# A change to a kernel

A Trainium2 kernel in Tile. Each change is traced through the code before it is run; then its result is given, and at the end why.

## The inputs

From the reference program:

~~~python
kernel_name = 'mk_adj_preln_d2_adj_512_a450c2'
def setup_inputs(seed: int = 0):
    np.random.seed(seed)
    _w = jnp.asarray
    def _rec_inputs():
        import jax
        import jax.numpy as jnp
        _gk = jax.random.key(seed)
        x = -0.0002928 + 1 * jax.random.normal(jax.random.fold_in(_gk, 1), (128, 128, 512), jnp.float32)
        _a = jax.random.bernoulli(jax.random.fold_in(_gk, 2), 0.03125, (128, 128, 128))
        _a = jnp.logical_or(_a, jnp.swapaxes(_a, -1, -2))
        _a = jnp.logical_or(_a, jnp.eye(128, dtype=bool))
        _af = _a.astype(jnp.float32)
        _af = _af * jax.random.uniform(jax.random.fold_in(_gk, 3), (128, 128, 128), jnp.float32, 0.05, 1)
        adj = _af
        _nm = jnp.ones((128, 128), dtype=bool)
        nodemask = jnp.where(_nm, 1.0, 0.0).astype(jnp.float32)
        return x, adj, nodemask
    x, adj, nodemask = _rec_inputs()
    def _L0_gnn_setup():
        import jax, jax.numpy as jnp
        import numpy as np
        B, N, DIN, DOUT, K = (4, 2048, 512, 512, 3)
        key = jax.random.key(seed)
        ks = jax.random.split(key, 8)
        X = jax.random.normal(ks[0], (B, N, DIN), dtype=jnp.float32)
        A = jax.random.uniform(ks[1], (B, N, N), dtype=jnp.float32)
        Wv = jax.random.normal(ks[2], (DIN, DOUT), dtype=jnp.float32) * 0.02
        bv = jax.random.normal(ks[3], (DOUT,), dtype=jnp.float32) * 0.02
        aw = jax.random.normal(ks[4], (2 * DOUT, 1), dtype=jnp.float32) * 0.05
        ab = jax.random.normal(ks[5], (1,), dtype=jnp.float32) * 0.05
        Wk = jax.random.normal(ks[6], (K, DIN, DOUT), dtype=jnp.float32) * 0.02
        bk = jax.random.normal(ks[7], (K, DOUT), dtype=jnp.float32) * 0.02
        return {'X': X, 'A': A, 'Wv': Wv, 'bv': bv, 'aw': aw, 'ab': ab, 'Wk': Wk, 'bk': bk}
    _L0_gnn_all = _L0_gnn_setup()
    _L0_gnn_in = {k: v for k, v in _L0_gnn_all.items() if k in ('Wv', 'bv', 'aw', 'ab', 'Wk', 'bk', )}
    del _L0_gnn_all
    def _L1_gnn_setup():
        import jax, jax.numpy as jnp
        import numpy as np
        B, N, IN_DIM, ATT_DIM = (2, 8192, 512, 512)
        key = jax.random.key(seed)
        k1, k2, k3, k4 = jax.random.split(key, 4)
        X = jax.random.normal(k1, (B, N, IN_DIM), dtype=jnp.float32)
        adj = jax.random.uniform(k2, (B, N, N), dtype=jnp.float32)
        mask = jnp.ones((B, N), dtype=jnp.float32)
        Wqk = jax.random.normal(k3, (IN_DIM, 2 * ATT_DIM), dtype=jnp.float32) / np.sqrt(IN_DIM)
        Wv = jax.random.normal(k4, (IN_DIM, IN_DIM), dtype=jnp.float32) / np.sqrt(IN_DIM)
        return {'X': X, 'adj': adj, 'mask': mask, 'Wqk': Wqk, 'Wv': Wv}
    _L1_gnn_all = _L1_gnn_setup()
    _L1_gnn_in = {k: v for k, v in _L1_gnn_all.items() if k in ('Wqk', 'Wv', )}
    del _L1_gnn_all
    return {
        "x": x,
        "adj": adj,
        "nodemask": nodemask,
        "L0_gnn_Wv": _L0_gnn_in["Wv"],
        "L0_gnn_bv": _L0_gnn_in["bv"],
        "L0_gnn_aw": _L0_gnn_in["aw"],
        "L0_gnn_ab": _L0_gnn_in["ab"],
        "L0_gnn_Wk": _L0_gnn_in["Wk"],
        "L0_gnn_bk": _L0_gnn_in["bk"],
        "L1_gnn_Wqk": _L1_gnn_in["Wqk"],
        "L1_gnn_Wv": _L1_gnn_in["Wv"],
    }
~~~

## The kernel

This version passes the check below.

~~~python
from contextlib import ExitStack
import concourse.bass as bass
import concourse.tile as tile
from concourse import mybir
from concourse.masks import make_identity
from concourse._compat import with_exitstack
FP = mybir.dt.float32
AF = mybir.ActivationFunctionType
OP = mybir.AluOpType
AX = mybir.AxisListType
@with_exitstack
def kernel_body(
    ctx: ExitStack,
    tc: tile.TileContext,
    x: bass.AP,
    adj: bass.AP,
    nodemask: bass.AP,
    wv0: bass.AP,
    bv0: bass.AP,
    aw: bass.AP,
    ab: bass.AP,
    wk: bass.AP,
    bk: bass.AP,
    wqk: bass.AP,
    wv1: bass.AP,
    out: bass.AP,
):
    nc = tc.nc
    B, N, D = x.shape
    K = wk.shape[0]
    P = 128
    DC = D // P
    HC = DC // 2
    HD = D // 2
    G = 2
    S32 = 32
    Q = P // S32
    NP = B // G
    EPS = 1e-5
    assert N == P and B <= P and B % G == 0 and D == 4 * P and K == 3
    const = ctx.enter_context(tc.tile_pool(name="const", bufs=1))
    loads = ctx.enter_context(tc.tile_pool(name="loads", bufs=3))
    front = ctx.enter_context(tc.tile_pool(name="front", bufs=2))
    small = ctx.enter_context(tc.tile_pool(name="small", bufs=3))
    ps_m = ctx.enter_context(tc.tile_pool(name="ps_m", bufs=4, space=bass.MemoryType.PSUM))
    ps_t = ctx.enter_context(tc.tile_pool(name="ps_t", bufs=4, space=bass.MemoryType.PSUM))
    dram = ctx.enter_context(tc.tile_pool(name="dram", bufs=3, space=bass.MemoryType.DRAM))
    setup_ctx = ExitStack()
    setup = setup_ctx.enter_context(tc.tile_pool(name="setup", bufs=1))
    late = {}
    def bcast(ap, offset, n):
        return bass.AP(tensor=ap.tensor, offset=ap.offset + offset, ap=[[0, P], [1, n]])
    xg, ag, agb = {}, {}, {}
    def load(p):
        s = slice(p * G, (p + 1) * G)
        xg[p] = loads.tile([P, G, D], FP, name="xg")
        nc.sync.dma_start(xg[p], x[s].rearrange("b n d -> n b d"))
        ag[p] = loads.tile([P, G, N], FP, name="ag")
        nc.sync.dma_start(ag[p], adj[s].rearrange("b n m -> n b m"))
        agb[p] = loads.tile([P, G, Q, S32], FP, name="agb", bufs=2)
        v = adj[s].rearrange("g (q b) (c i) -> c b (g q) i", b=S32, i=S32)
        for c in range(Q):
            nc.gpsimd.dma_start(agb[p][c * S32:(c + 1) * S32].rearrange("p g q i -> p (g q) i"), v[c])
    nc.scalar.preload_act_table_set("natural_log_exp_and_others")
    load(0)
    e01 = setup.tile([P, HC, 2, HD], FP, name="e01")
    nm = setup.tile([B, N], FP, name="nm")
    ab_bc = setup.tile([P, 1], FP, name="ab_bc")
    wpool = setup_ctx.enter_context(tc.tile_pool(name="wpool", bufs=2))
    uctx = ExitStack()
    upool = uctx.enter_context(tc.tile_pool(name="upool", bufs=2))
    aw_bc = upool.tile([P, 2, D], FP, name="aw_bc", bufs=1)
    nc.sync.dma_start(aw_bc.rearrange("p a d -> p (a d)"), bcast(aw, 0, 2 * D))
    bv_bc = upool.tile([P, D], FP, name="bv_bc", bufs=1)
    ident = const.tile([P, P], FP, name="ident")
    make_identity(nc, ident)
    eps = const.tile([P, 1], FP, name="eps")
    nc.vector.memset(eps, EPS)
    def spread(dst, col):
        nc.tensor.transpose(dst, col.to_broadcast([P, P]), ident)
    def wqk_chunk(a, o):
        w = wpool.tile([P, DC, P], FP, name=f"w{a}")
        at = a * D + o * P
        nc.scalar.dma_start(w, wqk[:, at:at + P].rearrange("(c p) o -> p c o", p=P))
        return w
    wchunks = {o: [wqk_chunk(a, o) for a in range(2)] for o in range(2)}
    u_bc = const.tile([P, 2, D], FP, name="u_bc")
    ucol = small.tile([P, 2, DC], FP, name="ucol", bufs=1)
    ccol = small.tile([P, 2], FP, name="ccol", bufs=1)
    cz = const.tile([P, 1], FP, name="cz")
    maskT = const.tile([P, B], FP, name="maskT")
    wscale = const.tile([P, B], FP, name="wscale")
    def attention_weights():
        for c in range(DC):
            w = upool.tile([P, D], FP, name="wv0_sb")
            nc.sync.dma_start(w, wv0[c * P:(c + 1) * P])
            for a in range(2):
                junk = front.tile([P, D], FP, name="junk", bufs=1)
                nc.vector.scalar_tensor_tensor(junk, w, 1.0, aw_bc[:, a, :], op0=OP.mult,
                                               op1=OP.mult, accum_out=ucol[:, a, c:c + 1])
        nc.sync.dma_start(bv_bc, bcast(bv0, 0, D))
        nc.sync.dma_start(ab_bc, bcast(ab, 0, 1))
        nc.sync.dma_start(nm, nodemask)
        for a in range(2):
            pu = ps_t.tile([P, DC, P], FP, name="pt")
            for c in range(DC):
                spread(pu[:, c, :], ucol[:, a, c:c + 1])
            nc.scalar.copy(u_bc[:, a, :], pu.rearrange("p c i -> p (c i)"))
        for a in range(2):
            junk = front.tile([P, D], FP, name="junk", bufs=1)
            nc.vector.scalar_tensor_tensor(junk, bv_bc, 1.0, aw_bc[:, a, :],
                                           op0=OP.mult, op1=OP.mult, accum_out=ccol[:, a:a + 1])
        nc.vector.tensor_scalar(cz, ccol[:, 0:1], ccol[:, 1:2], ab_bc, op0=OP.add, op1=OP.add)
        pm = ps_t.tile([P, DC, P], FP, name="pt")
        nc.tensor.transpose(pm[:, 0, :B], nm, ident[:B, :B])
        nc.scalar.copy(maskT, pm[:, 0, :B])
        nc.scalar.activation(wscale, maskT, AF.Copy, scale=float(D) ** -0.5)
    def rows(dst, w, kh):
        for c in range(DC):
            at = c * P + kh * HC * S32
            nc.sync.dma_start(dst[c * S32:(c + 1) * S32],
                              w[at:at + HC * S32].rearrange("(f a) o -> a f o", a=S32))
    def block0(pool, name, kh, nh):
        t = pool.tile([P, K, HC, HD], FP, name=name)
        rows(t[:, 0], wk[0, :, nh * HD:(nh + 1) * HD], kh)
        for k in range(1, K):
            src = wk[k, kh * HD:(kh + 1) * HD, nh * HD:(nh + 1) * HD]
            nc.sync.dma_start(t[:, k], src.rearrange("(c p) o -> p c o", p=P))
        return t
    def combine(b11, b12, b21, b22, name, shape):
        t = [const.tile([P] + shape, FP, name=f"{name}{i}") for i in range(1, 5)]
        nc.vector.tensor_sub(t[0], b12, b11)
        nc.vector.tensor_sub(t[1], b22, t[0])
        nc.vector.tensor_sub(t[2], b22, b12)
        nc.vector.tensor_sub(t[3], b21, t[1])
        return dict(zip((5, 6, 7, 4, 1, 2, 3), t + [b11, b21, b22]))
    bsum = const.tile([P, D], FP, name="bsum")
    blocks0, right0 = {}, {}
    def stacked_weights():
        blocks0["b11"] = block0(const, "b11", 0, 0)
        blocks0["b12"] = block0(bpool, "b12", 0, 1)
        blocks0["b22"] = block0(const, "b22", 1, 1)
        blocks0["b21"] = block0(const, "b21", 1, 0)
        nc.sync.dma_start(bsum, bcast(bk, 0, D))
        for k in range(1, K):
            t = bpool.tile([P, D], FP, name="bk_bc")
            nc.sync.dma_start(t, bcast(bk, k * D, D))
            nc.vector.tensor_add(bsum, bsum, t)
    e = {(kh, nh): e01 if (kh, nh) == (0, 1) else
         const.tile([P, HC, 2, HD], FP, name=f"e{kh}{nh}") for kh in range(2) for nh in range(2)}
    right1 = {}
    def score_matrix():
        pm = [ps_m.tile([P, D], FP, name="pm") for _ in range(DC)]
        for o in range(DC):
            ws = wchunks.pop(o)
            wt = []
            for a in range(2):
                p = ps_t.tile([P, DC, P], FP, name="pt")
                for c in range(DC):
                    nc.tensor.transpose(p[:, c, :], ws[a][:, c, :], ident)
                t = wpool.tile([P, D], FP, name=f"wt{a}")
                if a:
                    nc.scalar.copy(t, p.rearrange("p c i -> p (c i)"))
                else:
                    nc.scalar.copy(t.rearrange("p (f c a) -> p f c a", f=Q, c=DC),
                                   p.rearrange("p c (f a) -> p f c a", f=Q))
                wt.append(t)
            if o + 2 < DC:
                wchunks[o + 2] = [wqk_chunk(a, o + 2) for a in range(2)]
            for c in range(DC):
                nc.tensor.matmul(pm[c], wt[0][:, c * P:(c + 1) * P], wt[1],
                                 start=(o == 0), stop=(o == DC - 1))
        for c in range(DC):
            for nh in range(2):
                nc.scalar.copy(e[c // HC, nh][:, c % HC, 0, :], pm[c][:, nh * HD:(nh + 1) * HD])
    def norm_relu(src, name, pool):
        mv = small.tile([P, G, 2], FP, name="mv")
        for j in range(G):
            st = small.tile([P, 6], FP, name="st")
            nc.vector.bn_stats(st, src[:, j, :])
            nc.vector.bn_aggr(mv[:, j, :], st)
        mean, var = mv[:, :, 0], mv[:, :, 1]
        r = small.tile([P, 6, G], FP, name="r")
        nc.scalar.activation(r[:, 0], var, AF.Ln, bias=eps)
        nc.scalar.activation(r[:, 1], r[:, 0], AF.Exp, scale=-0.5)
        nc.vector.tensor_mul(r[:, 2], r[:, 1], r[:, 1])
        nc.vector.scalar_tensor_tensor(r[:, 3], var, EPS, r[:, 2], op0=OP.add, op1=OP.mult)
        nc.vector.tensor_scalar(r[:, 4], r[:, 3], -0.5, 1.5, op0=OP.mult, op1=OP.add)
        rs = small.tile([P, 2, G], FP, name="rs")
        nc.vector.tensor_mul(rs[:, 0], r[:, 1], r[:, 4])
        nc.vector.scalar_tensor_tensor(rs[:, 1], mean, -1.0, rs[:, 0], op0=OP.mult, op1=OP.mult)
        h = pool.tile([P, G, D], FP, name=name)
        for j in range(G):
            nc.scalar.activation(h[:, j, :], src[:, j, :], AF.Relu,
                                 bias=rs[:, 1, j:j + 1], scale=rs[:, 0, j:j + 1])
        return h
    cols = [const.tile([P, S32], FP, name=f"col{i}") for i in range(6)]
    for t in cols:
        nc.gpsimd.memset(t, 0.0)
    H, HV, S, PZ, X, SX, AT, T, TT, X1, H2, X2, SX2 = ({} for _ in range(13))
    def norm0(p):
        if p + 1 < NP and p + 1 not in xg:
            load(p + 1)
        h = H[p] = norm_relu(xg[p], "h", front)
        HV[p] = by_blocks(h)
    def score_sums(p):
        h = H[p]
        s = S[p] = cols[p % 3]
        for j in range(G):
            for a in range(2):
                junk = front.tile([P, D], FP, name="junk", bufs=1)
                nc.vector.scalar_tensor_tensor(junk, h[:, j, :], 1.0, u_bc[:, a, :], op0=OP.mult,
                                               op1=OP.mult, accum_out=s[:, a * G + j:a * G + j + 1])
        PZ[p] = spread_pair(s, "pz", p > 0)
    def by_blocks(h):
        hd = dram.tile([G, P, D], FP, name="hd")
        nc.sync.dma_start(hd.rearrange("g n d -> n g d"), h)
        hv = front.tile([P, G, Q, P], FP, name="hv")
        v = hd.rearrange("g (q b) (c i) -> c b (g q) i", b=S32, i=P)
        for c in range(DC):
            nc.sync.dma_start(hv[c * S32:(c + 1) * S32].rearrange("p g q i -> p (g q) i"), v[c])
        return hv
    def transposed(hv, dst):
        for j in range(G):
            nc.vector.transpose(dst[:, j].rearrange("p f (n b) -> p f n b", n=Q),
                                hv[:, j].rearrange("p n (f a) -> p f n a", f=Q))
    def spread_pair(col, name, by_dma):
        if by_dma:
            t = small.tile([P, S32], FP, name=f"{name}t", bufs=1)
            nc.vector.transpose(t, col)
            d = dram.tile([G, Q, S32], FP, name=f"{name}d")
            for j in range(G):
                nc.gpsimd.dma_start(d[j], t[j::S32])
            dst = front.tile([P, G, N], FP, name=name, bufs=1)
            nc.gpsimd.dma_start(dst.rearrange("p g n -> p (g n)"), bcast(d, 0, G * N))
            return dst
        pz = ps_t.tile([P, DC, P], FP, name="pt")
        for j in range(G):
            spread(pz[:, j, :], col[:, j:j + 1])
        return pz[:, :G]
    def attention(p, room):
        a, s, pz = ag.pop(p), S.pop(p), PZ.pop(p)
        z = room.rearrange("p (g n) -> p g n", g=G)
        for j in range(G):
            nc.vector.tensor_scalar(z[:, j, :], pz[:, j, :], s[:, G + j:G + j + 1], cz, op0=OP.add, op1=OP.add)
        nc.vector.scalar_tensor_tensor(z, z, 0.2, z, op0=OP.mult, op1=OP.max)
        ex = z
        nc.scalar.activation(ex, z, AF.Exp)
        d = small.tile([P, 2, G], FP, name="d")
        for j in range(G):
            nc.vector.scalar_tensor_tensor(ex[:, j, :], ex[:, j, :], 1.0, a[:, j, :], op0=OP.mult,
                                           op1=OP.mult, accum_out=d[:, 0, j:j + 1])
        nc.vector.tensor_scalar(d[:, 0], d[:, 0], 1e-12, None, op0=OP.add)
        nc.vector.reciprocal(d[:, 1], d[:, 0])
        t = T[p] = front.tile([P, G, N], FP, name="t", bufs=1)
        for j in range(G):
            nc.vector.tensor_scalar(t[:, j, :], ex[:, j, :], d[:, 1, j:j + 1], None, op0=OP.mult)
        AT[p] = front.tile([P, G, N], FP, name="aT", bufs=3)
        nc.vector.transpose(AT[p].rearrange("p g n -> p (g n)"),
                            agb.pop(p).rearrange("p g q i -> p (g q i)"))
        for j in range(G):
            b = p * G + j
            nc.scalar.activation(AT[p][:, j, :], AT[p][:, j, :], AF.Copy, scale=maskT[:, b:b + 1])
    def t_transposed(p):
        t, tt = T.pop(p), front.tile([P, G, 2, N], FP, name="tt", bufs=1)
        pt = ps_t.tile([P, DC, P], FP, name="pt")
        for j in range(G):
            nc.tensor.transpose(pt[:, j, :], t[:, j, :], ident)
        nc.scalar.copy(tt[:, :, 0, :], pt[:, :G, :])
        pt = ps_t.tile([P, DC, P], FP, name="pt")
        for j in range(G):
            nc.tensor.matmul(pt[:, j, :], t[:, j, :], tt[:, j, 0, :], start=True, stop=True)
        nc.scalar.copy(tt[:, :, 1, :], pt[:, :G, :])
        TT[p] = tt
    def propagate(p):
        h, tt = H.pop(p), TT.pop(p)
        for j in range(G):
            for kh in range(2):
                pt = ps_t.tile([P, HC, 2, N], FP, name="pt")
                for c in range(HC):
                    at = (kh * HC + c) * P
                    nc.tensor.matmul(pt[:, c].rearrange("p k n -> p (k n)"), h[:, j, at:at + P],
                                     tt[:, j].rearrange("p k n -> p (k n)"), start=True, stop=True)
                nc.scalar.copy(X[p][:, 1:3, j, kh].rearrange("p k c n -> p c k n"), pt)
    def left_sums(a, pool, name, width):
        s = pool.tile([P, 4] + width, FP, name=name, bufs=1)
        nc.vector.tensor_add(s[:, 0], a[1, 0], a[1, 1])
        nc.vector.tensor_sub(s[:, 1], s[:, 0], a[0, 0])
        nc.vector.tensor_sub(s[:, 2], a[0, 0], a[1, 0])
        nc.vector.tensor_sub(s[:, 3], a[0, 1], s[:, 1])
        return dict(zip((5, 6, 7, 3, 1, 2, 4),
                        [s[:, 0], s[:, 1], s[:, 2], s[:, 3], a[0, 0], a[0, 1], a[1, 1]]))
    def products(left, right):
        def product(bank, i, first):
            _, n, m = left[i].shape
            chunks = [(k, c) for k in range(n) for c in range(m // P)]
            for at, (k, c) in enumerate(chunks):
                r = right[i][:, k, c]
                nc.tensor.matmul(bank[:, :r.shape[-1]], left[i][:, k, c * P:(c + 1) * P], r,
                                 start=(first and at == 0), stop=(at == len(chunks) - 1),
                                 skip_group_check=True)
        return product
    def prepare0(p):
        a = {(j, kh): X[p][:, :, j, kh].rearrange("p k c n -> p k (c n)")
             for j in range(G) for kh in range(2)}
        SX[p] = left_sums(a, front, "sx", [K, HD])
    def strassen0(p, steps):
        product = products(SX.pop(p), right0)
        X.pop(p)
        lo, hi = bsum[:, :HD], bsum[:, HD:]
        hb = X1[p] = front.tile([P, G, D], FP, name="x1", bufs=3)
        s = front.tile([P, 4, HD], FP, name="s0", bufs=1)
        ba, bb, bc = (ps_m.tile([P, D], FP, name="pm") for _ in range(3))
        a, b, c = ba[:, :HD], bb[:, :HD], bc[:, :HD]
        product(ba, 1, True)
        nc.vector.tensor_add(s[:, 0], a, hi)
        nc.vector.tensor_add(s[:, 1], a, lo)
        product(bb, 6, True)
        nc.vector.tensor_add(s[:, 2], b, s[:, 1])
        steps[0]()
        product(bc, 7, True)
        steps[1](s[:, 1])
        product(bb, 5, False)
        nc.vector.tensor_add(s[:, 3], b, s[:, 0])
        nc.vector.tensor_add(hb[:, 1, HD:], c, s[:, 3])
        steps[2]()
        end(s[:, 3, :G])
        product(ba, 2, False)
        nc.vector.tensor_add(hb[:, 0, :HD], a, lo)
        product(bb, 3, False)
        nc.vector.tensor_add(hb[:, 0, HD:], b, s[:, 0])
        product(bc, 4, False)
        nc.vector.tensor_add(hb[:, 1, :HD], c, s[:, 2])
        xs = xg.pop(p)
        for j in range(G):
            nc.vector.scalar_tensor_tensor(hb[:, j, :], hb[:, j, :], 0.0, xs[:, j, :],
                                           op0=OP.max, op1=OP.add)
    def strassen1(p, ahead):
        product = products(SX2.pop(p), R1)
        X2.pop(p)
        yv = late["p"].tile([P, G, 2, 2, HD], FP, name="yv")
        o = [[yv[:, j, nh].rearrange("p k d -> p (k d)") for nh in range(2)] for j in range(G)]
        s = late["p"].tile([P, 3, D], FP, name="s1")
        a, b, c = (ps_m.tile([P, D], FP, name="pm") for _ in range(3))
        product(a, 1, True)
        nc.scalar.copy(s[:, 0], a)
        product(b, 6, True)
        nc.vector.tensor_add(s[:, 1], b, s[:, 0])
        product(c, 7, True)
        agg = [aggregate(p, 0)]
        product(b, 5, False)
        nc.vector.tensor_add(s[:, 2], b, s[:, 0])
        nc.vector.tensor_add(o[1][1], c, s[:, 2])
        if ahead < NP:
            score_sums(ahead)
        product(a, 2, False)
        nc.scalar.copy(o[0][0], a)
        agg.append(aggregate(p, 1))
        H2.pop(p), AT.pop(p)
        product(b, 3, False)
        nc.vector.tensor_add(o[0][1], b, s[:, 0])
        product(c, 4, False)
        nc.vector.tensor_add(o[1][0], c, s[:, 1])
        return yv, scores(p, yv, agg)
    def aggregate(p, j):
        pa = ps_t.tile([P, D], FP, name="pt")
        nc.tensor.matmul(pa, AT[p][:, j, :], H2[p][:, j, :], start=True, stop=True)
        return pa
    def scores(p, yv, agg):
        w = cols[3 + p % 3]
        for j in range(G):
            junk = front.tile([P, D], FP, name="junk", bufs=1)
            b = p * G + j
            nc.vector.scalar_tensor_tensor(
                junk.rearrange("p (k d) -> p k d", k=2), agg[j].rearrange("p (k d) -> p k d", k=2),
                wscale[:, b:b + 1], yv[:, j, :, 0, :], op0=OP.mult, op1=OP.mult,
                accum_out=w[:, j:j + 1])
        return w
    def finish(peak, p, yv, ws, pw):
        w = ws[:, :6 * G].rearrange("p (k g) -> p k g", g=G)
        nc.vector.tensor_reduce(peak, pw, AX.X, OP.max, negate=True)
        for j in range(G):
            ej = front.tile([P, N], FP, name="ej")
            nc.scalar.activation(ej, pw[:, j, :], AF.Exp, bias=peak[:, j:j + 1],
                                 accum_out=w[:, 2, j:j + 1])
        nc.vector.tensor_add(w[:, 3], w[:, 0], peak)
        nc.scalar.activation(w[:, 4], w[:, 3], AF.Exp)
        nc.vector.reciprocal(w[:, 5], w[:, 2])
        nc.vector.tensor_mul(w[:, 3], w[:, 4], w[:, 5])
        x1 = X1.pop(p)
        for j in range(G):
            o = x1[:, j, :].rearrange("p (k d) -> p k d", k=2)
            nc.vector.scalar_tensor_tensor(o, yv[:, j, :, 1, :], w[:, 3, j:j + 1], o,
                                           op0=OP.mult, op1=OP.add)
        nc.sync.dma_start(out[p * G:(p + 1) * G].rearrange("b n d -> n b d"), x1)
    def begin(p):
        X[p] = front.tile([P, K, G, 2, HC, N], FP, name="x")
        transposed(HV.pop(p), X[p][:, 0].rearrange("p j h c n -> p j (h c) n"))
    norm0(0)
    attention_weights()
    score_sums(0)
    attention(0, front.tile([P, D], FP, name="junk", bufs=1)[:, :G * N])
    uctx.close()
    bpool = setup_ctx.enter_context(tc.tile_pool(name="bpool", bufs=1))
    score_matrix()
    stacked_weights()
    t_transposed(0)
    begin(0)
    propagate(0)
    prepare0(0)
    right0.update(combine(name="t", shape=[K, HC, HD], **blocks0))
    norm0(1)
    score_sums(1)
    for kh in range(2):
        for nh in range(2):
            rows(e[kh, nh][:, :, 1, :], wv1[:, nh * HD:(nh + 1) * HD], kh)
    R1 = None
    ends = []
    def end(peak=None):
        while ends:
            finish(small.tile([P, G], FP, name="peak") if peak is None else peak, *ends.pop())
    for p in range(NP + 1):
        if p < NP:
            if p + 1 < NP:
                n = p + 1
                steps = (lambda: begin(n), lambda room: attention(n, room), lambda: t_transposed(n))
            else:
                steps = (lambda *_: None,) * 3
            strassen0(p, steps)
            if p + 1 < NP:
                propagate(p + 1)
        else:
            end()
        if p == 0:
            right1.update(combine(e[0, 0], e[0, 1], e[1, 0], e[1, 1], "f", [HC, 2, HD]))
            setup_ctx.close()
            R1 = {i: t.rearrange("p (s c) k o -> p s c (k o)", s=1) for i, t in right1.items()}
            late["p"] = ctx.enter_context(tc.tile_pool(name="late", bufs=1))
        if p < NP:
            H2[p] = norm_relu(X1[p], "h2", late["p"])
            hv2 = by_blocks(H2[p])
        if p + 2 < NP:
            norm0(p + 2)
        if p > 0:
            yv, w = strassen1(p - 1, p + 2)
        elif p + 2 < NP:
            score_sums(p + 2)
        if p + 1 < NP:
            prepare0(p + 1)
        if p > 0:
            ends.append((p - 1, yv, w, spread_pair(w, "pw", p < NP)))
        if p < NP:
            X2[p] = late["p"].tile([P, G, 2, HC, N], FP, name="x2")
            transposed(hv2, X2[p].rearrange("p j h c n -> p j (h c) n"))
            a = {(j, kh): X2[p][:, j, kh:kh + 1].rearrange("p k c n -> p k (c n)")
                 for j in range(G) for kh in range(2)}
            SX2[p] = left_sums(a, late["p"], "sx2", [1, HD])
    end()
_INS = ['x', 'adj', 'nodemask', 'L0_gnn_Wv', 'L0_gnn_bv', 'L0_gnn_aw', 'L0_gnn_ab', 'L0_gnn_Wk',
        'L0_gnn_bk', 'L1_gnn_Wqk', 'L1_gnn_Wv']
def kernel(**inputs):
    import numpy as _np
    import concourse.bacc as _bacc
    import concourse.tile as _tile
    from concourse import mybir as _mybir
    from concourse.bass_utils import run_bass_kernel_spmd as _run
    nc = _bacc.Bacc("TRN2", target_bir_lowering=False, num_devices=1)
    arrays, args = {}, []
    for name in _INS:
        a = _np.ascontiguousarray(inputs[name])
        arrays[f"in_{name}_dram"] = a
        args.append(nc.dram_tensor(f"in_{name}_dram", a.shape, _mybir.dt.from_np(a.dtype), kind="ExternalInput").ap())
    args.append(nc.dram_tensor("out_0_dram", inputs['x'].shape, _mybir.dt.float32, kind="ExternalOutput").ap())
    with _tile.TileContext(nc) as tc:
        kernel_body(tc, *args)
    r = _run(nc, [arrays], core_ids=[0])
    return r.results[0]["out_0_dram"]
~~~

## The check

Each version is built for the chip and then run in the instruction-level simulator with its race detector on. The run must end, and the outputs must be finite and agree with the reference within bounds. A version can fail by a data race, a semaphore race, a deadlock, NaN or inf, wrong values, a read of memory that it has not written, or a refusal by the build. The simulator fills memory that was never written with NaN and refuses most reads of bytes that still belong to an earlier tile. Tile gives a tile its slot at its first write; tiles of one tag take their slots in the order in which the code first writes them, while other ready work may be reordered; a deadlock over slots is found when the kernel is built. The race detector takes semaphore waits and drains, with what follows from them, as order. Queue order serves between TensorE's matmuls and transposes, except in the row-tile case below; on another engine it does not order a compute instruction's write after an earlier compute instruction's read, whatever the distance. It also counts as data races, when nothing orders them, two engines on one PSUM bank and 32-partition quadrant, reads included; two matmuls from different row tiles of one tiling mode into one bank and quadrant; and two Pool instructions in which different Q7 cores both read or both write the same 16 partitions, the cores being counted from each operand's start partition. A wait on an engine's compute instruction covers its earlier compute instructions. Most reads of SBUF or PSUM bytes last written under another tensor's name are refused, padding included.

## Change 1, to the kernel above

~~~diff
--- before.py
+++ after.py
@@ -52,30 +52,42 @@
         return bass.AP(tensor=ap.tensor, offset=ap.offset + offset, ap=[[0, P], [1, n]])
     xg, ag, agb = {}, {}, {}
     def load(p):
+        load_x(p)
+        load_agb(p)
+    def load_x(p):
         s = slice(p * G, (p + 1) * G)
         xg[p] = loads.tile([P, G, D], FP, name="xg")
         nc.sync.dma_start(xg[p], x[s].rearrange("b n d -> n b d"))
         ag[p] = loads.tile([P, G, N], FP, name="ag")
         nc.sync.dma_start(ag[p], adj[s].rearrange("b n m -> n b m"))
+    def load_agb(p, gate=None):
+        s = slice(p * G, (p + 1) * G)
         agb[p] = loads.tile([P, G, Q, S32], FP, name="agb", bufs=2)
+        if gate is not None:
+            nc.gpsimd.tensor_copy(agb[p][:, 0, 0, 0:1], gate)
         v = adj[s].rearrange("g (q b) (c i) -> c b (g q) i", b=S32, i=S32)
         for c in range(Q):
             nc.gpsimd.dma_start(agb[p][c * S32:(c + 1) * S32].rearrange("p g q i -> p (g q) i"), v[c])
     nc.scalar.preload_act_table_set("natural_log_exp_and_others")
-    load(0)
+    load_x(0)
     e01 = setup.tile([P, HC, 2, HD], FP, name="e01")
     nm = setup.tile([B, N], FP, name="nm")
     ab_bc = setup.tile([P, 1], FP, name="ab_bc")
+    awc = setup.tile([P, 2, DC], FP, name="awc")
+    bvc = setup.tile([P, DC], FP, name="bvc")
     wpool = setup_ctx.enter_context(tc.tile_pool(name="wpool", bufs=2))
-    uctx = ExitStack()
-    upool = uctx.enter_context(tc.tile_pool(name="upool", bufs=2))
-    aw_bc = upool.tile([P, 2, D], FP, name="aw_bc", bufs=1)
-    nc.sync.dma_start(aw_bc.rearrange("p a d -> p (a d)"), bcast(aw, 0, 2 * D))
-    bv_bc = upool.tile([P, D], FP, name="bv_bc", bufs=1)
+    b12 = setup.tile([P, K, HC, HD], FP, name="b12")
+    f = [const.tile([P, HC, 2, HD], FP, name=f"f{i}") for i in range(1, 5)]
+    wv0_sb = [f[c // 2].rearrange("p c k o -> p (c k o)")[:, c % 2 * D:(c % 2 + 1) * D]
+              for c in range(DC)]
+    aw_bc = f[2].rearrange("p c k o -> p (c k o)").rearrange("p (a d) -> p a d", a=2)
+    awr = f[3].rearrange("p c k o -> p (c k o)")[0:1]
     ident = const.tile([P, P], FP, name="ident")
     make_identity(nc, ident)
     eps = const.tile([P, 1], FP, name="eps")
     nc.vector.memset(eps, EPS)
+    ones = const.tile([P, P], FP, name="ones")
+    nc.vector.memset(ones, 1.0)
     def spread(dst, col):
         nc.tensor.transpose(dst, col.to_broadcast([P, P]), ident)
     def wqk_chunk(a, o):
@@ -83,34 +95,41 @@
         at = a * D + o * P
         nc.scalar.dma_start(w, wqk[:, at:at + P].rearrange("(c p) o -> p c o", p=P))
         return w
-    wchunks = {o: [wqk_chunk(a, o) for a in range(2)] for o in range(2)}
+    nc.scalar.dma_start(awr, aw.rearrange("n o -> o n"))
+    wchunks = {0: [wqk_chunk(a, 0) for a in range(2)]}
+    for c in range(DC):
+        nc.sync.dma_start(wv0_sb[c], wv0[c * P:(c + 1) * P])
+    wchunks[1] = [wqk_chunk(a, 1) for a in range(2)]
     u_bc = const.tile([P, 2, D], FP, name="u_bc")
     ucol = small.tile([P, 2, DC], FP, name="ucol", bufs=1)
     ccol = small.tile([P, 2], FP, name="ccol", bufs=1)
     cz = const.tile([P, 1], FP, name="cz")
     maskT = const.tile([P, B], FP, name="maskT")
     wscale = const.tile([P, B], FP, name="wscale")
-    def attention_weights():
+    def wv0_sums():
+        for a in range(2):
+            pb = ps_t.tile([P, D], FP, name="pt")
+            nc.tensor.matmul(pb, ones[0:1, :], awr[:, a * D:(a + 1) * D], start=True, stop=True)
+            nc.scalar.copy(aw_bc[:, a, :], pb)
         for c in range(DC):
-            w = upool.tile([P, D], FP, name="wv0_sb")
-            nc.sync.dma_start(w, wv0[c * P:(c + 1) * P])
             for a in range(2):
                 junk = front.tile([P, D], FP, name="junk", bufs=1)
-                nc.vector.scalar_tensor_tensor(junk, w, 1.0, aw_bc[:, a, :], op0=OP.mult,
+                nc.vector.scalar_tensor_tensor(junk, wv0_sb[c], 1.0, aw_bc[:, a, :], op0=OP.mult,
                                                op1=OP.mult, accum_out=ucol[:, a, c:c + 1])
-        nc.sync.dma_start(bv_bc, bcast(bv0, 0, D))
-        nc.sync.dma_start(ab_bc, bcast(ab, 0, 1))
-        nc.sync.dma_start(nm, nodemask)
+    def attention_weights():
         for a in range(2):
             pu = ps_t.tile([P, DC, P], FP, name="pt")
             for c in range(DC):
                 spread(pu[:, c, :], ucol[:, a, c:c + 1])
             nc.scalar.copy(u_bc[:, a, :], pu.rearrange("p c i -> p (c i)"))
         for a in range(2):
-            junk = front.tile([P, D], FP, name="junk", bufs=1)
-            nc.vector.scalar_tensor_tensor(junk, bv_bc, 1.0, aw_bc[:, a, :],
-                                           op0=OP.mult, op1=OP.mult, accum_out=ccol[:, a:a + 1])
-        nc.vector.tensor_scalar(cz, ccol[:, 0:1], ccol[:, 1:2], ab_bc, op0=OP.add, op1=OP.add)
+            nc.vector.scalar_tensor_tensor(awc[:, a], awc[:, a], 1.0, bvc, op0=OP.mult,
+                                           op1=OP.mult, accum_out=ccol[:, a:a + 1])
+        pc = ps_t.tile([P, D], FP, name="pt")
+        for a in range(2):
+            nc.tensor.matmul(pc[:, 0:1], ones, ccol[:, a:a + 1], start=(a == 0), stop=(a == 1))
+        nc.vector.tensor_add(cz, pc[:, 0:1], ab_bc)
+    def masks():
         pm = ps_t.tile([P, DC, P], FP, name="pt")
         nc.tensor.transpose(pm[:, 0, :B], nm, ident[:B, :B])
         nc.scalar.copy(maskT, pm[:, 0, :B])
@@ -121,14 +140,13 @@
             nc.sync.dma_start(dst[c * S32:(c + 1) * S32],
                               w[at:at + HC * S32].rearrange("(f a) o -> a f o", a=S32))
     def block0(pool, name, kh, nh):
-        t = pool.tile([P, K, HC, HD], FP, name=name)
+        t = b12 if pool is None else pool.tile([P, K, HC, HD], FP, name=name)
         rows(t[:, 0], wk[0, :, nh * HD:(nh + 1) * HD], kh)
         for k in range(1, K):
             src = wk[k, kh * HD:(kh + 1) * HD, nh * HD:(nh + 1) * HD]
             nc.sync.dma_start(t[:, k], src.rearrange("(c p) o -> p c o", p=P))
         return t
-    def combine(b11, b12, b21, b22, name, shape):
-        t = [const.tile([P] + shape, FP, name=f"{name}{i}") for i in range(1, 5)]
+    def combine(b11, b12, b21, b22, t):
         nc.vector.tensor_sub(t[0], b12, b11)
         nc.vector.tensor_sub(t[1], b22, t[0])
         nc.vector.tensor_sub(t[2], b22, b12)
@@ -138,41 +156,41 @@
     blocks0, right0 = {}, {}
     def stacked_weights():
         blocks0["b11"] = block0(const, "b11", 0, 0)
-        blocks0["b12"] = block0(bpool, "b12", 0, 1)
+        blocks0["b12"] = block0(None, "b12", 0, 1)
         blocks0["b22"] = block0(const, "b22", 1, 1)
         blocks0["b21"] = block0(const, "b21", 1, 0)
-        nc.sync.dma_start(bsum, bcast(bk, 0, D))
-        for k in range(1, K):
-            t = bpool.tile([P, D], FP, name="bk_bc")
-            nc.sync.dma_start(t, bcast(bk, k * D, D))
-            nc.vector.tensor_add(bsum, bsum, t)
+    def bias():
+        pb = ps_t.tile([P, D], FP, name="pt")
+        nc.tensor.matmul(pb, ones[:K, :], bsum[:K], start=True, stop=True)
+        nc.scalar.copy(bsum, pb)
     e = {(kh, nh): e01 if (kh, nh) == (0, 1) else
          const.tile([P, HC, 2, HD], FP, name=f"e{kh}{nh}") for kh in range(2) for nh in range(2)}
     right1 = {}
-    def score_matrix():
-        pm = [ps_m.tile([P, D], FP, name="pm") for _ in range(DC)]
-        for o in range(DC):
-            ws = wchunks.pop(o)
-            wt = []
-            for a in range(2):
-                p = ps_t.tile([P, DC, P], FP, name="pt")
-                for c in range(DC):
-                    nc.tensor.transpose(p[:, c, :], ws[a][:, c, :], ident)
-                t = wpool.tile([P, D], FP, name=f"wt{a}")
-                if a:
-                    nc.scalar.copy(t, p.rearrange("p c i -> p (c i)"))
-                else:
-                    nc.scalar.copy(t.rearrange("p (f c a) -> p f c a", f=Q, c=DC),
-                                   p.rearrange("p c (f a) -> p f c a", f=Q))
-                wt.append(t)
-            if o + 2 < DC:
-                wchunks[o + 2] = [wqk_chunk(a, o + 2) for a in range(2)]
+    pms = []
+    def score_matrix(o):
+        if o == 0:
+            pms.extend(ps_m.tile([P, D], FP, name="pm") for _ in range(DC))
+        ws = wchunks.pop(o)
+        wt = []
+        for a in range(2):
+            p = ps_t.tile([P, DC, P], FP, name="pt")
             for c in range(DC):
-                nc.tensor.matmul(pm[c], wt[0][:, c * P:(c + 1) * P], wt[1],
-                                 start=(o == 0), stop=(o == DC - 1))
+                nc.tensor.transpose(p[:, c, :], ws[a][:, c, :], ident)
+            t = wpool.tile([P, D], FP, name=f"wt{a}")
+            if a:
+                nc.scalar.copy(t, p.rearrange("p c i -> p (c i)"))
+            else:
+                nc.scalar.copy(t.rearrange("p (f c a) -> p f c a", f=Q, c=DC),
+                               p.rearrange("p c (f a) -> p f c a", f=Q))
+            wt.append(t)
+        if o + 2 < DC:
+            wchunks[o + 2] = [wqk_chunk(a, o + 2) for a in range(2)]
         for c in range(DC):
-            for nh in range(2):
-                nc.scalar.copy(e[c // HC, nh][:, c % HC, 0, :], pm[c][:, nh * HD:(nh + 1) * HD])
+            nc.tensor.matmul(pms[c], wt[0][:, c * P:(c + 1) * P], wt[1],
+                             start=(o == 0), stop=(o == DC - 1))
+            if o == DC - 1:
+                for nh in range(2):
+                    nc.scalar.copy(e[c // HC, nh][:, c % HC, 0, :], pms[c][:, nh * HD:(nh + 1) * HD])
     def norm_relu(src, name, pool):
         mv = small.tile([P, G, 2], FP, name="mv")
         for j in range(G):
@@ -199,7 +217,7 @@
         nc.gpsimd.memset(t, 0.0)
     H, HV, S, PZ, X, SX, AT, T, TT, X1, H2, X2, SX2 = ({} for _ in range(13))
     def norm0(p):
-        if p + 1 < NP and p + 1 not in xg:
+        if 0 < p < NP - 1:
             load(p + 1)
         h = H[p] = norm_relu(xg[p], "h", front)
         HV[p] = by_blocks(h)
@@ -255,6 +273,9 @@
         t = T[p] = front.tile([P, G, N], FP, name="t", bufs=1)
         for j in range(G):
             nc.vector.tensor_scalar(t[:, j, :], ex[:, j, :], d[:, 1, j:j + 1], None, op0=OP.mult)
+        if p > 0:
+            transposed_adj(p)
+    def transposed_adj(p):
         AT[p] = front.tile([P, G, N], FP, name="aT", bufs=3)
         nc.vector.transpose(AT[p].rearrange("p g n -> p (g n)"),
                             agb.pop(p).rearrange("p g q i -> p (g q i)"))
@@ -397,18 +418,32 @@
         X[p] = front.tile([P, K, G, 2, HC, N], FP, name="x")
         transposed(HV.pop(p), X[p][:, 0].rearrange("p j h c n -> p j (h c) n"))
     norm0(0)
+    wv0_sums()
+    nc.sync.dma_start(bvc, bv0.rearrange("(p c) -> p c", c=DC))
+    nc.sync.dma_start(awc, aw.rearrange("(a p c) o -> p a (c o)", a=2, c=DC))
+    nc.sync.dma_start(ab_bc, bcast(ab, 0, 1))
+    nc.sync.dma_start(bsum[:K], bk)
+    score_matrix(0)
+    stacked_weights()
+    score_matrix(1)
     attention_weights()
     score_sums(0)
+    score_matrix(2)
     attention(0, front.tile([P, D], FP, name="junk", bufs=1)[:, :G * N])
-    uctx.close()
-    bpool = setup_ctx.enter_context(tc.tile_pool(name="bpool", bufs=1))
-    score_matrix()
-    stacked_weights()
+    score_matrix(3)
+    bias()
     t_transposed(0)
     begin(0)
     propagate(0)
     prepare0(0)
-    right0.update(combine(name="t", shape=[K, HC, HD], **blocks0))
+    right0.update(combine(t=[const.tile([P, K, HC, HD], FP, name=f"t{i}") for i in range(1, 5)],
+                          **blocks0))
+    load_x(1)
+    load_agb(0, u_bc[:, 0, 0:1])
+    load_agb(1)
+    nc.sync.dma_start(nm, nodemask)
+    masks()
+    transposed_adj(0)
     norm0(1)
     score_sums(1)
     for kh in range(2):
@@ -432,7 +467,7 @@
         else:
             end()
         if p == 0:
-            right1.update(combine(e[0, 0], e[0, 1], e[1, 0], e[1, 1], "f", [HC, 2, HD]))
+            right1.update(combine(e[0, 0], e[0, 1], e[1, 0], e[1, 1], f))
             setup_ctx.close()
             R1 = {i: t.rearrange("p (s c) k o -> p s c (k o)", s=1) for i, t in right1.items()}
             late["p"] = ctx.enter_context(tc.tile_pool(name="late", bufs=1))
~~~

### Trace

1. The diff in order.
- `load` splits into `load_x` (`xg`, `ag`; sync DMAs) and `load_agb` (`agb`; gpsimd DMAs), the latter with an optional Pool `tensor_copy` gate.
- The setup pool gains `awc`, `bvc`, `b12`; `upool` and `bpool` go.
- `f` (four const tiles, 4 KiB each) is created early; `wv0_sb`, `aw_bc` and `awr` become views of it. `ones` is new.
- `wv0_sums`, `attention_weights`, `masks` and `bias` replace broadcasts with matmuls in `ps_t`.
- `combine` takes its destination list.
- `score_matrix` is cut into four calls over a shared `pms`.
- `norm0` loads under a new condition; `transposed_adj` leaves `attention`.
- The prologue order changes.

2. Shapes of the views. Each `f[i]` is [128,2,2,256], flat 1024 columns. `wv0_sb[c]`: c=0 is f[0] columns 0:512, c=1 is f[0] 512:1024, c=2 and c=3 the same in f[1]. `aw_bc` is f[2] as [128,2,512]. `awr` is partition 0 of f[3], [1,1024]; `aw` is (1024,1), so `aw.rearrange("n o -> o n")` is [1,1024]. They match, and no two views overlap.

3. Are f bytes read before a write, or under another name? `nc.sync.dma_start(wv0_sb[c], ...)` writes f[0] and f[1]; `nc.scalar.copy(aw_bc[:, a, :], pb)` writes f[2]; `nc.scalar.dma_start(awr, ...)` writes the one row of f[3] that is read. All are views of the same tile objects. Later `combine(..., f)` overwrites each tile in full with `tensor_sub`, where `t[0]` is written before `t[1]` reads it. The old reads (DVE on f[0..2], PE on f[3]) are recorded accesses of the same tiles, so the write-after-read edges are emitted by Tile.

4. Matmul broadcast of `aw`: `nc.tensor.matmul(pb, ones[0:1, :], awr[:, a*D:(a+1)*D], start=True, stop=True)` has K=1, M=128, N=512: one 2 KiB bank exactly. Both operands start at partition 0. Each output row is 1.0·aw, as the old broadcast gave. `start=True` clears the bits of that bank and all quadrants, as the Trainium skill's PSUM page states. `ones` is filled by a DVE memset beforehand.

5. The new `cz`. Old: two full dot products of `bv` with the halves of `aw`, plus `ab`. New: `awc[p,a,c]` = aw[512a+4p+c] and `bvc[p,c]` = bv[4p+c], so the indices agree. `accum_out=ccol[:, a:a+1]` is a partial sum per partition. The two matmuls with `ones` [128,128] and N=1 accumulate, start at a=0 and stop at a=1, into `pc[:, 0:1]`, giving the sum over p and a on every partition. `tensor_add(cz, pc[:, 0:1], ab_bc)` has one PSUM input and one SBUF input, which is legal. The in-place output on `awc[:, a]` is elementwise at identical addresses, and `awc` is not read again. The value is the same up to rounding.

6. `bias`: `bsum[:K]` receives the three rows of `bk`; the matmul with `ones[:K, :]` sums them into all 128 partitions; ACT copies over `bsum`. Is the overwrite of rows 0..2 unordered with the PE read? The copy depends on `pb`, the output of that matmul, so it comes after. It runs before `strassen0` reads `lo` and `hi`.

7. Score accumulation across calls. `pms` takes four `ps_m` slots, one bank each, at o=0; `start` holds only at o=0 and `stop` at o=3. Does any other work use `ps_m` in between? `attention_weights`, `score_sums(0)` and `attention(0)` use only `ps_t`, in the other four banks, so no zero region touches `pms`. At o=3 the copies of `pms[c]` follow the last matmul of that bank.

8. Slots of `pt` (4). `PZ[0]` is live from `score_sums(0)` to `attention(0)`; `score_matrix(2)` writes two `pt` tiles meanwhile, each released by its ACT copy. At most three are live, and none waits on `attention(0)`. Trip o=0 fills `wt0`, `wt1` and asks for chunk 2, whose slot is chunk 0's, freed by transposes already written; o=1 asks for chunk 3 likewise; o=2 and o=3 ask for nothing. No cycle appears.

9. Loads. Is any pair missed or loaded twice? `load_x(0)` is at the start; pair 1 comes from `load_x(1)` and `load_agb(1)` before `norm0(1)`; `norm0(1)` loads 2; `norm0(p)` for p up to 62 loads p+1=63; `norm0(63)` loads nothing. Each of 0..63 is loaded once. `agb` has two slots: 0 and 1, then 2 in `norm0(1)`, after `transposed_adj(0)` popped and read 0. At step n, `attention(n)` reads agb n before `norm0(n+1)` loads n+2. `xg` 3 is loaded in `norm0(2)`, after `strassen0(0)` has read `xg` 0.

10. The gate. `nc.gpsimd.tensor_copy(agb[p][:, 0, 0, 0:1], gate)` is [128,1] from `u_bc[:, 0, 0:1]`, both SBUF, so Pool may do it. `u_bc` is written in full by ACT in `attention_weights`. The four DMAs then overwrite every partition and column. DMA after Pool write is a write-after-write on one tile, ordered by a semaphore; the stray value never reaches the transpose. Both start at partition 0, so Q7 cores keep their own partitions.

11. Masks moved late. First reader of `maskT` is `transposed_adj(0)`; `masks()` stands just before it and the `nm` DMA before that. `wscale` is read only in `scores`. `attention(0)` skips the transposition through `if p > 0`, and the explicit call fills `AT[0]` well before `aggregate(0, 0)`. `aT` keeps three slots with the same order.

12. Names and closing. `combine` receives `t=[...]` with `**blocks0` keys b11, b12, b21, b22; the second call is positional with five arguments. The local `b12` exists before `block0(None, ...)`. `b12` is read only by `t[0]` and `t[2]` in the first combine, before `setup_ctx.close()`, and the returned dict holds b11, b21, b22 from const. No use of `upool`, `bpool` or `uctx` remains.

13. Space: removed `upool` is 4+2+4 KiB, with `bpool` (8 KiB) in its place afterwards; added is 6 KiB for `b12`, 0.5 KiB for `ones` and under 100 bytes for the rest. `f` existed in const before and coexisted with setup. The setup phase shrinks. After closing, `late` needs 26 KiB, beside the old setup peak of about 30.5 KiB, so 0.5 KiB more const fits.

14. Weighing: no fault has followed from any step. The riskiest new access is the reuse of `f` as scratch before `combine` overwrites it; same-tile dependencies close it, since all views derive from the `f` tiles themselves. The gate's overwrite closes by the DMAs covering the whole tile. The forecast is a pass.

Verdict before the run: it passes the check (chance of passing: 85 in 100).

### Result

The version passed the check.

## Why change 1 passed

A near version read memory that it had not written, or went out of bounds:

~~~text
RuntimeError: Attempt to read data for sbuf tensor maskT_122 (id: 29) accessed memory that's uninitialized
~~~

From that version to this one:

~~~diff
--- before.py
+++ after.py
@@ -442,7 +442,7 @@
     load_agb(0, u_bc[:, 0, 0:1])
     load_agb(1)
-    transposed_adj(0)
     nc.sync.dma_start(nm, nodemask)
     masks()
+    transposed_adj(0)
     norm0(1)
     score_sums(1)
~~~

The place most easily broken is the mask's late arrival. `maskT` used to be filled inside `attention_weights`, ahead of `attention(0)`. Now `nm` is fetched and `masks()` called near the end of the prologue, while the adjacency work that needs the mask, `scale=maskT[:, b:b + 1]`, is cut out of `attention` into `transposed_adj`.

Two lines keep it right. `if p > 0:` stops `attention(0)` from scaling by the mask early. The explicit `transposed_adj(0)` stands after `nc.sync.dma_start(nm, nodemask)` and `masks()`, so the copy into `maskT` is an earlier write that Tile can order the scaling behind. Tile's dependency tracking goes by access history in written order, so a write traced later cannot serve an earlier read.

The near version differs only in having `transposed_adj(0)` before those two lines. Its run stopped with `maskT_122` "uninitialized". The message names the tensor and not the instruction, but the ScalarE scaling in `transposed_adj(0)` is the only read of `maskT` written ahead of the copy that fills it. For later pairs `attention(n)` follows the prologue, so the mask is already there.

The other reuse, `f` as scratch for `wv0_sb`, `aw_bc` and `awr`, goes through views of the same tiles, and `combine` rewrites them only after their traced readers.

On a chip. No chip run of this version is shown, and a pass in the simulator leaves that open.

The trace in hindsight. The forecast was right. Step 11 decided it: it placed `masks()` and the `nm` load ahead of `transposed_adj(0)`, which is exactly the difference from the near version.

One phrase in step 11 is false: "First reader of `maskT` is `transposed_adj(0)`". The first reader is inside `masks()`, where `nc.scalar.activation(wscale, maskT, AF.Copy, ...)` follows the copy that fills `maskT`; `transposed_adj(0)` is the next. The conclusion stands. Step 1 is also wrong to list `masks` among the functions that replace broadcasts with matmuls: it holds the old transpose and copies unchanged, only moved, and nothing rested on that.

The space figures of step 13 recount correctly: 10 KiB for `upool`, 8 KiB for `bpool`, 26 KiB for `late`. The pass settles, for the build and simulator, the space, the slots of `pt` and the gate's overwrite. No step rested on left-out lines.

To carry over. When a change moves the filling of a shared constant tile to a later call and splits its reader into a separate function, check that every call of the reader, including the first pair's special one, is written after the filling.
